# A change to a kernel

A Trainium2 kernel in raw Bass. Each change is traced through the code before it is run; then its result is given, and at the end why.

## The inputs

From the reference program:

~~~python
kernel_name = 'mk_xattn_ffn_d2_seqx_r4_218cd8'
~~~

The reference program's inputs, by name, type and shape:

~~~text
x: float32 [4, 1024, 256]
ctx_1024: float32 [4, 77, 256]
mask_SxS2_bk1: bool [1024, 77]
L0_xattn_W_q: float32 [256, 256]
L0_xattn_b_q: float32 [256]
L0_xattn_W_k: float32 [256, 256]
L0_xattn_b_k: float32 [256]
L0_xattn_W_v: float32 [256, 256]
L0_xattn_b_v: float32 [256]
L0_xattn_W_o: float32 [256, 256]
L0_xattn_b_o: float32 [256]
L0_ffn_Wg: float32 [256, 32]
L0_ffn_W1: float32 [32, 256, 128]
L0_ffn_W2: float32 [32, 128, 256]
L0_ffn_W3: float32 [32, 256, 128]
L0_ffn_Ws1: float32 [256, 256]
L0_ffn_Ws2: float32 [256, 256]
L0_ffn_Ws3: float32 [256, 256]
L1_xattn_Wq: float32 [256, 256]
L1_xattn_bq: float32 [256]
L1_xattn_Wk: float32 [256, 256]
L1_xattn_bk: float32 [256]
L1_xattn_Wv: float32 [256, 256]
L1_xattn_bv: float32 [256]
L1_xattn_We: float32 [256, 256]
L1_xattn_be: float32 [256]
L1_ffn_k0: bool [512, 1024]
L1_ffn_k1: bool [1024, 1024]
L1_ffn_k2: bool [1024, 256]
L1_ffn_s0: float32 []
L1_ffn_s1: float32 []
L1_ffn_s2: float32 []
~~~

## The kernel

This version passes the check below. Parts that the changes do not touch are left out, as marked.

~~~python
import math
from contextlib import ExitStack
import concourse.bass as bass
from concourse import mybir
F32, F32R = mybir.dt.float32, mybir.dt.float32r
BF16, F16 = mybir.dt.bfloat16, mybir.dt.float16
I32, U32, U8 = mybir.dt.int32, mybir.dt.uint32, mybir.dt.uint8
ALU = mybir.AluOpType
ACT = mybir.ActivationFunctionType
X_AXIS = mybir.AxisListType.X
ds = bass.ds
P = 128
BATCH, SEQ, D = 4, 1024, 256
KC = D // P
TOKENS = BATCH * SEQ
TILES = TOKENS // P
MT = 4
MACROS = TILES // MT
MW = MT * P
# ... lines 20 to 23 left out
GROUP = P // GROUPS
# ... lines 25 to 32 left out
EXPERTS, TOPK, HID = 32, 4, 128
CAP = 4 * TOKENS * TOPK // EXPERTS
ETILES = TOKENS * TOPK // P + EXPERTS
AHEAD = 8
REGION = CAP + P
SLOTS = EXPERTS * REGION
ROW = D + 3 * TOPK
NOWHERE = 2.0 ** 15
ROWBUFS = 4
# ... lines 42 to 50 stand in the diff
PAIRS = TILES // 2
PW = 2 * P
FIRST = 3
GBUFS = 4
# ... lines 55 to 59 left out
SECOND_LOAD = 84
# ... lines 61 to 63 left out
FEAT = 1024
FC = FEAT // P
# ... lines 66 to 68 left out
def every(eng, n, body, width=2):
    for u in range(width):
        body(u, u, 0)
    with eng.Fori(1, n // width - 1) as g:
# ... lines 73 to 80 left out
class Steps:
    def __init__(self, eng, sem, per=0):
        self.eng, self.sem, self.per, self.base, self.n = eng, sem, per, 0, 0
# ... lines 84 to 86 left out
    def done(self, ins):
        self.n += 1
        ins.then_inc(self.sem, 1)
        self.eng.wait_ge(self.sem, self.base + self.n)
def build(nc, a, out):
# ... lines 92 to 94 left out
    def sem(name):
        n_sem[0] += 1
        in_use.append(nc.alloc_semaphore(f"{name}_{n_sem[0]}"))
        return in_use[-1]
# ... lines 99 to 111 left out
    x_rows = nc.dram_tensor("x_rows", (SLOTS + P, ROW), F32, kind="Internal").ap()
    y_rows = nc.dram_tensor("y_rows", (TOKENS * TOPK, D), F32, kind="Internal").ap()
    X = always("X", [P, TILES, D])
    ident = always("ident", [P, P])
# ... lines 116 to 118 left out
    before = always("before", [P, P], BF16)
# ... lines 120 to 139 left out
    b0_flat, b1_flat, b2_flat = (b[:].rearrange("p c n -> p (c n)").bitcast(F32) for b in (B0, B1, B2))
    class Norm:
        def __init__(self, st, sem=sem):
# ... lines 143 to 146 left out
            self.summed, self.var_ready, self.var_eps, self.rstd_ready, self.held = (
                sem(n) for n in ("stats_summed", "var_ready", "var_eps", "rstd_ready", "held"))
# ... lines 149 to 178 left out
    def columns(sp, dst, row, loaded):
        turned = row.rearrange("(r o w) -> r w o", r=GROUPS, o=KC)
        with nc.allow_non_contiguous_dma(reason="one value of a bias to each partition"):
            for r in range(GROUPS):
                sp.dma_start(dst[r * GROUP:(r + 1) * GROUP, :], turned[r]).then_inc(loaded, 16)
# ... lines 184 to 194 left out
    class KeysValues:
        def __init__(self, st, carve, w, psK, psE):
# ... lines 197 to 210 left out
            self.k_in, self.v_in, self.bv_in, self.rows_in, self.k_ready, self.k_done, self.k_out, self.v_done, self.v_out = (
                sem(s) for s in ("k_in", "v_in", "bv_in", "bk_in", "k_ready", "k_done", "k_out", "v_done", "v_out"))
            self.v_stored, self.v_back, self.vs_blank, self.placed, self.v1_out, self.finished = (
                sem(s) for s in ("v_stored", "v_back", "vs_blank", "v_placed", "v1_out", "v_finished"))
            self.v_topped, self.v_turned, self.v_paired, self.v_spread, self.v_scaled, self.own_s = (
                sem(s) for s in ("v_topped", "v_turned", "v_paired", "v_spread", "v_scaled", "kv_own"))
# ... lines 217 to 268 left out
        def blanks(self, eng):
            eng.memset(self.VS[:, :, :, HD:VW], 1.0).then_inc(self.vs_blank, 1)
            eng.memset(KB[:, :, :, :, KEYS:KEYW], 0.0)
        def place_keys(self, eng):
            for o in range(KC):
                eng.wait_ge(self.k_out, o + 1)
# ... lines 275 to 278 left out
        def place_values(self, eng):
            eng.wait_ge(self.v_back, 16 * BATCH)
            for c in range(PCH):
                last = eng.tensor_tensor(
                    self.VC[:, :, 3 * c:3 * c + 3], self.VR[:, :, c].unsqueeze(2).to_broadcast([P, BATCH, 3, VW]),
                    head_of_pair[:, c, HEAD0[c]:HEAD0[c] + 3].unsqueeze(1).unsqueeze(3).to_broadcast(
                        [P, BATCH, 3, VW]), ALU.mult)
            last.then_inc(self.placed, 1)
# ... lines 287 to 293 left out
        def turn_top(self, pe):
            pe.wait_ge(self.v_topped, 1)
            pe.transpose(self.psE[0:1, 0:KEYS], self.v_top[:], ident[0:KEYS, 0:KEYS]).then_inc(self.v_turned, 1)
# ... lines 297 to 328 left out
    class Queries:
        def __init__(self, st, w):
# ... lines 331 to 339 left out
            self.q_in, self.bias_in, self.wq_ready = (sem(s) for s in ("q_in", "bias_in", "wq_ready"))
            self.shift_ready, self.xn_ready, self.turned, self.x_out, self.q_done, self.q_out = (
                sem(s) for s in ("shift_ready", "xn_ready", "turned", "x_out", "q_done", "q_out"))
# ... lines 343 to 370 left out
        def high(self, act, m):
# ... lines 372 to 374 left out
            act.activation(self.XT[m % 2][:], self.psX[m % 2][:], ACT.Copy).then_inc(self.x_out, 1)
# ... lines 376 to 382 left out
        def turn_in(self, pe, m):
# ... lines 384 to 386 left out
            turn(pe, self.XN[m % 2], self.psX[m % 2]).then_inc(self.turned, 1)
# ... lines 388 to 398 left out
    def front(w):
# ... lines 400 to 404 left out
        pair_i = space(st, "pair_i", [P, TILES, TOPK], I32)
        zero_v = space(st, "zero_v", [BATCH * HEADS, (KPAD - KEYS) * VW])
        psK = banks(st, "psK", [P, KC, MW])
        kv = KeysValues(st, lambda n, s: space(st, n, s)[:], w, [psK[:, 0], psK[:, 1]], psK[:, 0])
        ctx_in, mask_in, cleared, consts, ident_ready, zeroed, ctx_turned, ctx_out, side_ready = (sem(s) for s in (
            "ctx_in", "mask_in", "cleared", "consts", "ident_ready", "zeroed", "ctx_turned", "ctx_out", "side_ready"))
        x_in = [sem("x_in") for _ in range(MACROS)]
        x_flat = a["x"].rearrange("b s d -> (b s) d")
        with nc.Block() as block:
            @block.sync
            def _(sp):
# ... lines 416 to 420 left out
                kv.load(sp)
                q.load(sp)
                for m in range(1, MACROS):
# ... lines 424 to 428 left out
                kv.store(sp)
                sp.dma_start(x_rows[SLOTS:SLOTS + P, :], zero_row[:, 0:ROW]).then_inc(cleared, 16)
                sp.wait_ge(cleared, 32)
                kv.fetch(sp)
            @block.gpsimd
            def _(pool):
                ready = Steps(pool, consts)
                ready.done(pool.memset(ones[:], 1.0))
                pool.affine_select(out=ident[:], in_=ones[:], compare_op=ALU.is_equal, fill=0.0, base=0,
# ... lines 438 to 456 left out
                pool.iota(pair_i[:], pattern=[[P * TOPK, TILES], [1, TOPK]], base=0, channel_multiplier=TOPK)
# ... lines 458 to 460 left out
                kv.blanks(pool)
                q.power(pool, 1)
                q.power(pool, 2)
                pool.wait_ge(side_ready, 1)
# ... lines 465 to 472 stand in the diff
                dve.tensor_reduce(side_of_row[:], head_of_row[:].rearrange("p (r j) -> p j r", j=2), X_AXIS,
                                  ALU.add).then_inc(side_ready, 1)
                def stats(m):
# ... lines 476 to 479 left out
                for m in range(MACROS):
                    if m + 2 < MACROS:
                        stats(m + 2)
                    if m == 0:
# ... lines 484 to 487 left out
                        dve.tensor_scalar(minus_ident[:], ident[:], -1.0, None, ALU.mult)
                    if m == 0:
                        kv.values_out(dve)
                        kv.top(dve)
                    if m == 2:
                        kv.power(dve)
                    if m == 3:
                        kv.scale(dve)
# ... lines 496 to 498 left out
                    if m == 6:
                        kv.low(dve)
            @block.scalar
            def _(act):
# ... lines 503 to 507 left out
                kv.permute(act)
                q.apply(act, 0)
                kv.keys_out(act)
                q.high(act, 0)
                q.weights_high(act)
                q.apply(act, 1)
                for m in range(MACROS):
                    if m + 1 < MACROS:
                        q.high(act, m + 1)
# ... lines 517 to 523 stand in the diff
                pe.wait_ge(ident_ready, 1)
                pe.wait_ge(ctx_in, 16)
                for c in range(KC):
                    for b in range(BATCH):
                        last = pe.transpose(q.psQ[:, c, b * P:b * P + KEYS], ctx[:, b, c * P:(c + 1) * P],
                                            ident[0:KEYS, 0:KEYS])
                    last.then_inc(ctx_turned, 1)
                pe.wait_ge(ctx_out, KC)
                kv.keys(pe)
                q.turn_in(pe, 0)
                kv.values(pe)
                for m in range(MACROS):
                    if m + 1 < MACROS:
                        q.turn_in(pe, m + 1)
                    if m == 2:
                        kv.turn_top(pe)
                    if m == 3:
                        kv.spread(pe)
# ... lines 542 to 546 left out
    def outputs_of(p):
        return y_rows[p * PW * TOPK:(p + 1) * PW * TOPK, :].rearrange("(t p k) d -> p t (k d)", p=P, k=TOPK)
    def fetch_first(sp, fetched):
        for p in range(FIRST):
            sp.dma_start(first_rows(p), outputs_of(p)).then_inc(fetched[p], 16)
    class Feed:
        def __init__(self, st, w, fetched):
            self.w = w
            self.G = [space(st, "G", [P, 2, TOPK * D]) for _ in range(GBUFS)]
# ... lines 556 to 562 left out
            self.fetched = fetched + [sem("fetched") for _ in range(GBUFS)]
            self.q_in, self.bias_in, self.wq_ready = (sem(s) for s in ("q_in", "bias_in", "wq_ready"))
            self.halved, self.paired, self.summed, self.sum_own = (sem(s) for s in ("halved", "paired", "summed", "sum_own"))
            self.stats_out, self.var_ready, self.var_eps, self.rstd_ready, self.shift_ready = (
                sem(s) for s in ("stats_out", "var_ready", "var_eps", "rstd_ready", "shift_ready"))
            self.xn_ready, self.turned, self.x_out, self.q_done, self.q_out = (
                sem(s) for s in ("xn_ready", "turned", "x_out", "q_done", "q_out"))
        def due(self, t, k, first):
            p, rest = divmod(t - k, 2)
            return [p] if rest == 0 and first <= p < PAIRS else []
        def rows(self, p):
            return first_rows(p) if p < FIRST else self.G[(p - FIRST) % GBUFS][:]
        def landed(self, eng, p):
            if p < FIRST:
                eng.wait_ge(self.fetched[p], 16)
            else:
                eng.wait_ge(self.fetched[FIRST + (p - FIRST) % GBUFS], 16 * ((p - FIRST) // GBUFS + 1))
# ... lines 580 to 582 left out
        def fetch(self, sp):
            for p in range(FIRST, PAIRS):
                if p - GBUFS >= FIRST:
                    sp.wait_ge(self.summed, p - GBUFS + 1)
                sp.dma_start(self.rows(p), outputs_of(p)).then_inc(self.fetched[FIRST + (p - FIRST) % GBUFS], 16)
        def halve(self, pool, p):
            self.landed(pool, p)
            g, n = self.rows(p), p - FRONT + 1
# ... lines 591 to 670 left out
    def attend(w, masked, clear_outputs, load_ahead, tail=None, gate=None, fetched=None):
# ... lines 672 to 686 left out
        loaded, padded, scored, max_ready, shifted, expd, turned, hi_out, lo_out = (sem(s) for s in (
            "loaded", "padded", "scored", "max_ready", "shifted", "expd", "turned", "hi_out", "lo_out"))
        pv_done, rden_ready, normed, c_turned, c_out, y_done, added, biased, y_cleared, wo_scaled = (sem(s) for s in (
# ... lines 690 to 739 left out
        with nc.Block() as block:
            @block.sync
            def _(sp):
# ... lines 743 to 748 left out
                sp.dma_start(wo[:], w["wo"].rearrange("(c p) n -> p c n", p=P)).then_inc(loaded, 16)
                sp.dma_start(bo[:], w["bo"].rearrange("(o n) -> o n", o=1).to_broadcast([P, D])).then_inc(loaded, 16)
# ... lines 751 to 754 left out
                if clear_outputs:
                    y_flat = y_rows.rearrange("(p n) d -> p (n d)", p=P)
                    width, n = zero_row[:].shape[1], 16
                    for i in range(0, TOKENS * TOPK * D // P, n * width):
                        sp.dma_start(y_flat[:, i:i + n * width].rearrange("p (n w) -> p n w", w=width),
                                     zero_row[:].unsqueeze(1).to_broadcast([P, n, width])).then_inc(y_cleared, 16)
                    sp.wait_ge(y_cleared, 16 * (TOKENS * TOPK * D // P // (n * width)))
            @block.gpsimd
            def _(pool):
# ... lines 764 to 770 left out
                if feed:
                    for p in range(PAIRS + 1):
                        if p < PAIRS:
                            feed.power(pool, p)
                        if p == 1:
                            pool.wait_ge(loaded, 32)
# ... lines 777 to 782 left out
                else:
                    pool.wait_ge(loaded, 32)
# ... lines 785 to 789 left out
                if gate:
                    for m in range(MT - 1):
                        gate.power(pool, m)
                    def in_step(t, j):
                        if j == 0:
                            pool.wait_ge(normed, min(t - 1, TILES))
                        elif j == 1:
                            pool.wait_ge(max_ready, min(2 * t + 4, 2 * TILES))
                        elif j == 2:
                            pool.wait_ge(lo_out, min(NG * t + 2, NG * TILES))
                        else:
                            pool.wait_ge(pv_done, min(t, TILES))
                    for m in range(SCATTERED_EARLY):
                        half = MT * TOPK // 2
# ... lines 804 to 811 stand in the diff
                    dve.wait_ge(scored, 2 * t + h + 1)
                    if h == 0 and not below(t, 2):
                        dve.wait_ge(shifted, 2 * t - 2)
                    m = mx[u][:, h * HH:(h + 1) * HH].rearrange("p (r j) -> p r j", r=2)
# ... lines 816 to 885 left out
                dve.wait_ge(loaded, 32)
# ... lines 887 to 952 left out
            def _(pe):
                def scores(t, u):
# ... lines 955 to 964 left out
                    for c in range(KC):
                        for r in range(GROUPS):
                            rows = slice(r * GROUP, (r + 1) * GROUP)
# ... lines 968 to 1000 left out
                def turn_context(t, u):
# ... lines 1002 to 1004 left out
                    for c in range(KC):
                        last = pe.transpose(psM[:, c * P:(c + 1) * P],
                                            CX[u][:].rearrange("p h v -> p (h v)")[:, c * P:(c + 1) * P], ident[:])
# ... lines 1008 to 1073 left out
    class Gate:
        def __init__(self, st):
            def keep(n):
                return nc.alloc_semaphore(f"gate_{n}")
# ... lines 1078 to 1083 stand in the diff
            self.wg = in_b2("wg", [P, KC, EXPERTS])
            self.dl, self.el = (in_b2(n, [P, MT, EXPERTS]) for n in ("dl", "el"))
            self.mx, self.sm, self.rs = (in_b2(n, [P, MT]) for n in ("mx", "sm", "rs"))
            self.top = in_b2("top", [P, MT, 8])
            self.idx = in_b2("idx", [P, MT, 8], U32)
            self.slotf = in_b2("slotf", [P, MT, TOPK])
            self.hot = in_b2("hot", [P, MT, TOPK, EXPERTS // 2]).bitcast(BF16)
# ... lines 1091 to 1096 left out
            self.slot_s = [space(st, "slot_s", [P, MT * TOPK], I32) for _ in range(ROWBUFS)]
# ... lines 1098 to 1114 left out
        def all_rows(self, sp):
            sp.wait_ge(self.tails_st, 16 * EXPERTS)
            for b in range(ROWBUFS):
                sp.wait_ge(self.scattered[b], SCATTERS * len(range(b, MACROS, ROWBUFS)))
        def recycled(self, eng, m):
            if m >= ROWBUFS:
                eng.wait_ge(self.scattered[m % ROWBUFS], SCATTERS * (m // ROWBUFS))
# ... lines 1122 to 1137 left out
        def scatter(self, pool, m, lo, hi, in_step):
            pool.wait_ge(self.xn_ready, 2 * m + 2)
            pool.wait_ge(self.top_out, m + 1)
            pool.wait_ge(self.slots_s, m + 1)
            for i in range(lo, hi):
                in_step(i)
                pool.indirect_dma_start(
                    x_rows[:, :], bass.IndirectOffsetOnAxis(ap=self.slot_s[m % ROWBUFS][:, i:i + 1], axis=0),
                    self.rows[m % ROWBUFS][:, i // TOPK, :], None, bounds_check=SLOTS - 1, oob_is_err=False,
                ).then_inc(self.scattered[m % ROWBUFS], 16)
        def apply(self, act, m, h):
            u = m % 2
            act.wait_ge(self.off_ready, m + 1)
            if h == 0:
                self.recycled(act, m)
                act.activation(self.rows[m % ROWBUFS][:, :, D + TOPK:D + 2 * TOPK], pair_id[:, m * MT:(m + 1) * MT, :], ACT.Copy)
# ... lines 1154 to 1221 left out
        def index(self, dve, m):
# ... lines 1223 to 1227 left out
            self.own.done(dve.tensor_scalar(self.rows[m % ROWBUFS][:, :, D:D + TOPK], self.idx[:, :, 0:TOPK], 1.0, None, ALU.add))
        def mark(self, dve, m):
            self.own.done(dve.tensor_tensor(
                self.hot, self.rows[m % ROWBUFS][:, :, D:D + TOPK].unsqueeze(3).to_broadcast([P, MT, TOPK, EXPERTS]),
                self.name[:].unsqueeze(1).unsqueeze(1).to_broadcast([P, MT, TOPK, EXPERTS]), ALU.is_equal))
# ... lines 1233 to 1239 left out
        def limit(self, dve, m):
# ... lines 1241 to 1243 left out
            self.own.done(dve.scalar_tensor_tensor(out=self.pos, in0=self.pen, scalar=float(4 * SLOTS), in1=self.pos,
                                                   op0=ALU.mult, op1=ALU.add))
        def slots(self, dve, m):
            self.own.done(dve.tensor_tensor(self.prod, self.hot, self.pos.unsqueeze(2).to_broadcast(
                [P, MT, TOPK, EXPERTS]), ALU.mult))
# ... lines 1249 to 1251 left out
    class Tail:
        def __init__(self, norm, XN, name):
            self.norm, self.XN = norm, XN
            self.xn_ready, self.turned = sem(f"{name}_xn_ready"), sem(f"{name}_turned")
        def join(self, added, psS):
            self.added, self.psX = added, psS[:, 0:KC, :]
# ... lines 1258 to 1269 left out
        def turn_first(self, pe):
            pe.wait_ge(self.xn_ready, 1)
            turn(pe, self.XN, self.psX).then_inc(self.turned, 1)
    class LastTail(Tail):
        def __init__(self, norm, XN, XH, XL):
            super().__init__(norm, XN, "last")
            self.XH, self.XL = XH, XL
            self.x_hi, self.x_lo = sem("first_x_hi"), sem("first_x_lo")
        def vector(self, dve, t):
            self.statistics(dve, t)
            if t == 0:
                dve.wait_ge(self.x_hi, 1)
                dve.tensor_tensor(self.XL, self.psX, self.XH, ALU.subtract).then_inc(self.x_lo, 1)
        def scalar(self, act, t):
            if t == -1:
                act.wait_ge(self.turned, 1)
                act.activation(self.XH, self.psX, ACT.Copy).then_inc(self.x_hi, 1)
# ... lines 1287 to 1293 stand in the diff
        w1, w3 = gate.w1, b0_flat[:, 0:KC * SHID].rearrange("p (c n) -> p c n", c=KC)
        spread = gate.prod.rearrange("p t k e -> p (t k e)").rearrange("p (k u j) -> p k u j", k=2, u=2)
        tails_f, ntile = gate.tails_f, gate.ntile
        tails = space(st, "tails", [P, EXPERTS], I32)
# ... lines 1298 to 1301 left out
        psX = banks(st, "psX", [P, KC, MW])
# ... lines 1303 to 1305 left out
        psL = psX[:, 0, 0:MT * EXPERTS].rearrange("p (t e) -> p t e", e=EXPERTS)
        gate.psC = psR[:, 0:(MT + 1) * EXPERTS].rearrange("p (t e) -> p t e", e=EXPERTS)
# ... lines 1308 to 1310 left out
        homes = dict(wk=early, wv=early, WK=early, KT=early, VS=late, VR=late, VC=third, bk=late,
                     bv=carver(plan_all[:].rearrange("p k j -> p (k j)").bitcast(F32)))
        kv = KeysValues(st, lambda n, s: homes[n](n, s), next_w, [psX[:, 0], psX[:, 1]],
                        psR[:, 384:512])
        h_done, silu_s, hs_s, z_done, z_added, w2_in, plan_s, plan_spread, plan_read, w3_in = (
            sem(s) for s in ("h_done", "silu", "hs", "z_done", "z_added", "w2_in", "plan_ready", "plan_spread", "plan_read", "w3_in"))
        tails_s, tails_st = sem("tails_ready"), gate.tails_st
        own_s, plan_own = sem("own"), sem("plan_own")
        GATED = list(range(GATED_EARLY, MACROS))
# ... lines 1320 to 1322 left out
        with nc.Block() as block:
            @block.sync
            def _(sp):
                sp.dma_start(w3, a["ws3"].rearrange("(c p) n -> p c n", p=P)).then_inc(w3_in, 16)
                sp.dma_start(w2[:], a["ws2"].rearrange("(c p) n -> p c n", p=P)).then_inc(w2_in, 16)
                kv.load(sp)
                kv.store(sp)
                kv.fetch(sp)
                def down(m):
                    sp.wait_ge(h_done, (m + 1) * 2 * KC)
                    load_down(sp, 2 * m, 2)
                    load_down(sp, EXPERTS // 2 + 2 * m, 2)
# ... lines 1335 to 1337 left out
                regs = [sp.alloc_register(f"tail_{n}") for n in range(LOADS)]
                for e in range(0, EXPERTS, LOADS):
                    sp.reg_load(regs, tails[0:1, e:e + LOADS])
                    for n in range(LOADS):
                        row = sp.snap(regs[n], min_val=(e + n) * REGION, max_val=(e + n) * REGION + CAP)
# ... lines 1343 to 1348 stand in the diff
                def in_step(n):
                    b, j = divmod(n - 3, STEPS)
                    if n < 3:
                        return
                    if j in (0, 1, 4, 5):
                        pool.wait_ge(h_done, min(4 * b + (1, 2, 0, 0, 3, 4)[j], 4 * MACROS))
                    elif j in (2, 3) and b:
# ... lines 1356 to 1363 stand in the diff
                def plan():
                    own = Steps(dve, plan_own)
                    own.done(dve.scalar_tensor_tensor(out=counts[:], in0=expert_id[:], scalar=-float(REGION), in1=gate.base[:],
                                                      op0=ALU.mult, op1=ALU.add))
                    own.done(dve.tensor_scalar(tails_f, counts[:], float(CAP), None, ALU.min))
                    dve.scalar_tensor_tensor(out=tails[:], in0=expert_id[:], scalar=float(REGION), in1=tails_f,
                                             op0=ALU.mult, op1=ALU.add).then_inc(tails_s, 1)
                    own.done(dve.tensor_scalar(nt_i[0][:], counts[:], float(CAP), float(P - 1), ALU.min, ALU.add))
# ... lines 1372 to 1389 left out
                    own.done(dve.tensor_scalar(aj[:], aj[:], float(SLOTS), None, ALU.min))
                    for k, v in enumerate((ej, aj)):
                        for u in range(2):
                            last = dve.tensor_scalar(spread[:, k, u, :], ident[:], v[:, u:u + 1], None, ALU.mult)
                    last.then_inc(plan_s, 1)
                def plan_out():
                    dve.wait_ge(plan_spread, 1)
                    dve.wait_ge(kv.v_out, 2)
                    dve.tensor_copy(plan_all[:], psR[:].rearrange("p (k j) -> p k j", k=2))
                    dve.tensor_scalar(own_f[:], psR[:, 0:ETILES], 1.0, None, ALU.add).then_inc(plan_read, 1)
# ... lines 1400 to 1405 left out
                def add_shared(m):
                    for h in range(2):
                        dve.wait_ge(z_done, m * 2 + h + 1)
                        x = X[:, ds(m * MT + 2 * h, 2), :]
                        dve.tensor_tensor(x, x, psZ[h][:], ALU.add).then_inc(z_added, 1)
                def body(b):
# ... lines 1412 to 1416 left out
                    if b == KEYS_AT + 2:
                        kv.values_out(dve)
                    if b == PLAN_AT + 1:
                        plan_out()
                    if b == TOP_AT:
                        kv.power(dve)
                    if b == TOP_AT + 1:
                        kv.scale(dve)
# ... lines 1425 to 1446 left out
            def _(act):
# ... lines 1448 to 1452 left out
                def rest_out(m):
                    act.wait_ge(gate.turned, 2 * m + 2)
                    act.activation(QT[:, :, m * MW:(m + 1) * MW], psX[:], ACT.Copy).then_inc(gate.xt_out, 2)
# ... lines 1456 to 1458 left out
                for b in range(MACROS):
# ... lines 1460 to 1464 left out
                    if b == KEYS_AT:
                        kv.permute(act)
                    silu(b, 1)
                    if b + TURNED_EARLY < MACROS:
                        rest_out(b + TURNED_EARLY)
                    if b == KEYS_AT:
                        kv.keys_out(act)
                    if b == TOP_AT + 2:
                        kv.high(act)
            @block.tensor
            def _(pe):
                def up(m, o):
                    for j, (w, loaded) in enumerate(((w1, gate.w1_in), (w3, w3_in))):
                        if m == 0 and o == 0:
                            pe.wait_ge(loaded, 16)
# ... lines 1480 to 1488 left out
                def rest_in(m):
                    pe.wait_ge(gate.l_shift, GATED[m - TURNED_EARLY] + 1)
                    for h in range(2):
                        gate.turn(pe, m, h, psX[:, :, h * MW // 2:(h + 1) * MW // 2])
# ... lines 1493 to 1504 left out
                for b in range(MACROS):
# ... lines 1506 to 1512 left out
                    if b == TOP_AT:
                        pe.wait_ge(plan_read, 1)
                        kv.turn_top(pe)
                    if b == TOP_AT + 1:
                        kv.spread(pe)
                    up(b, 1)
                    if b == KEYS_AT + 1:
                        kv.values(pe)
                    if b + TURNED_EARLY < MACROS:
# ... lines 1522 to 1529 left out
                                  stop=True).then_inc(plan_spread, 1)
                    if b == KEYS_AT:
                        pe.wait_ge(gate.l_shift, MACROS)
# ... lines 1533 to 1539 stand in the diff
        both = [space(st, "both", [P, HALF, 2, TOPK]) for _ in range(2)]
        to_gate = [space(st, "to_gate", [P, HALF, 2]) for _ in range(2)]
        pair = [space(st, "pair", [P, HALF], I32) for _ in range(2)]
        XT = [space(st, "XT", [P, KC, P]) for _ in range(2)]
# ... lines 1544 to 1546 left out
        YB = [space(st, "YB", [P, D]) for _ in range(AHEAD)]
        psX = [banks(st, "psX", [P, KC, P]) for _ in range(2)]
        psH = [banks(st, "psH", [P, 2 * HID]) for _ in range(2)]
        psT = [banks(st, "psT", [P, P]) for _ in range(2)]
# ... lines 1551 to 1557 stand in the diff
        w2 = W2.rearrange("p e n -> p (e n)")
        binary.place(st)
        with nc.Block() as block:
            @block.sync
            def _(sp):
                regs = [sp.alloc_register(f"first_row_{n}") for n in range(AHEAD)]
                def fetch(j, u, g):
# ... lines 1565 to 1581 stand in the diff
            @block.gpsimd
            def _(pool):
                def body(j, u, g):
                    pool.wait_ge(y_out, j + 1)
                    pool.indirect_dma_start(
                        y_rows[:, :], bass.IndirectOffsetOnAxis(ap=pair[u // HALF][:, u % HALF:u % HALF + 1], axis=0),
                        YB[u][:], None, bounds_check=TOKENS * TOPK - 1, oob_is_err=False).then_inc(stored[u], 16)
                for j in range(ETILES):
                    body(j, j % AHEAD, j // AHEAD)
            @block.scalar
            def _(act):
                def turned_out(j, v):
# ... lines 1594 to 1596 left out
                    act.activation(XT[v][:], psX[v][:], ACT.Copy).then_inc(xt_out, 1)
                turned_out(0, 0)
                turned_out(1, 1)
                def body(j, u, g):
# ... lines 1601 to 1604 left out
                    if not from_end(j, ETILES, 2):
                        turned_out(j + 2, u % 2)
                    if j in CONVERT_AT:
                        binary.convert(act, CONVERT_AT.index(j))
                for j in range(ETILES):
                    body(j, j % AHEAD, j // AHEAD)
            @block.vector
# ... lines 1612 to 1618 stand in the diff
                    own.done(dve.tensor_tensor(mine[h][:], rows[:, :, D:D + TOPK],
                                               own_f[:, ds(j, HALF)].unsqueeze(2).to_broadcast([P, HALF, TOPK]),
                                               ALU.is_equal))
                    own.done(dve.tensor_tensor(both[h][:], rows[:, :, D + TOPK:].rearrange("p t (b k) -> p t b k", b=2),
                                               mine[h][:].unsqueeze(2).to_broadcast([P, HALF, 2, TOPK]), ALU.mult))
                    own.done(dve.tensor_reduce(to_gate[h][:], both[h][:], X_AXIS, ALU.add))
                    if not below(j, AHEAD):
                        for i in range(HALF):
                            dve.wait_ge(stored[h * HALF + i], g * 16)
                    own.done(dve.tensor_scalar(pair[h][:], to_gate[h][:, :, 0], NOWHERE, None, ALU.add))
                    dve.sem_inc(met, 1)
                def y_store(j, u, g):
                    dve.wait_ge(y_done, j + 1)
                    if g is not None:
                        dve.wait_ge(stored[u], g * 16)
                    dve.tensor_scalar(YB[u][:], psY[u % 2][:], to_gate[u // HALF][:, u % HALF, 1:2], None,
                                      ALU.mult).then_inc(y_out, 1)
                def body(j, u, g):
                    if u % HALF == 2:
                        meta(j - 2, u // HALF, g)
# ... lines 1639 to 1648 left out
                    if not below(j, 2):
                        y_store(j - 2, (u - 2) % AHEAD, None if below(j, AHEAD + 2) else (g if u >= 2 else g - 1))
                    if j == CONVERT_AT[0] - 2:
                        binary.lines(dve)
                    if j in SUBTRACT_AT:
                        binary.difference(dve, SUBTRACT_AT.index(j))
                for j in range(ETILES):
                    body(j, j % AHEAD, j // AHEAD)
                dve.wait_ge(h_turned, ETILES)
                dve.tensor_copy(HT[1][:], psT[1][:]).then_inc(ht_out, 1)
                for k in (2, 1):
                    y_store(ETILES - k, AHEAD - k, ETILES // AHEAD - 1)
            @block.tensor
            def _(pe):
                pe.wait_ge(w_loaded[0], w_loaded[1])
                def turn_x(j, u, g):
                    pe.wait_ge(gathered[u], g * 16 + 16)
# ... lines 1666 to 1672 stand in the diff
                    pe.reg_load(regs[j // EXPERT_LOADS % 2], plan_all[0:1, 0, j:j + EXPERT_LOADS])
                def expert(j):
                    return pe.snap(regs[j // EXPERT_LOADS % 2][j % EXPERT_LOADS], min_val=0, max_val=EXPERTS - 1)
                def up(j, v, e):
# ... lines 1677 to 1679 left out
                    for c in range(KC):
                        last = pe.matmul(psH[v][:], XT[v][:, c], w13[c][:, ds(e * (2 * HID), 2 * HID)],
                                         start=c == 0, stop=c == KC - 1)
                    last.then_inc(h_done, 1)
                def turn_h(j, v):
# ... lines 1685 to 1687 left out
                    pe.transpose(psT[v][:], HB[v][:], ident[:]).then_inc(h_turned, 1)
                def down(j, v, e):
# ... lines 1690 to 1692 left out
                    pe.matmul(psY[v][:], HT[v][:], w2[:, ds(e * D, D)], start=True, stop=True).then_inc(y_done, 1)
# ... lines 1694 to 1696 left out
                def body(j, u, g):
                    up(j, u % 2, expert(j))
                    if j % EXPERT_LOADS == LOAD_AT and j + EXPERT_LOADS < ETILES:
# ... lines 1700 to 1704 left out
                    if not from_end(j, ETILES, 2):
                        turn_x(j + 2, (u + 2) % AHEAD, g + 1 if u >= AHEAD - 2 else g)
                for j in range(ETILES):
                    body(j, j % AHEAD, j // AHEAD)
                turn_h(ETILES - 1, 1)
                down(ETILES - 2, 0, expert(ETILES - 2))
                down(ETILES - 1, 1, expert(ETILES - 1))
        st.close()
    class BinaryWeights:
        PIECE = FEAT // 2
        def place(self, st):
            self.k1 = space(st, "k1", [P, FC, FEAT], U8)
            flat = self.k1[:].rearrange("p c n -> p (c n)")
            self.k0 = flat[:, 0:2 * KC * FEAT].rearrange("p (c n) -> p c n", c=2 * KC)
            self.k2 = flat[:, 2 * KC * FEAT:2 * KC * FEAT + FC * D].rearrange("p (c n) -> p c n", c=FC)
            self.s3 = space(st, "s3", [P, 3])
            self.small = [space(st, n, [P, 3]) for n in ("negative", "positive", "sign", "twice", "size")]
            self.shrunk = space(st, "shrunk", [P, 2])
# ... lines 1723 to 1741 stand in the diff
            own.done(dve.tensor_scalar(neg[:], self.s3[:], 0.0, -1.0, ALU.is_lt, ALU.mult))
            own.done(dve.tensor_tensor(sign[:], pos[:], neg[:], ALU.add))
            own.done(dve.tensor_scalar(twice[:], sign[:], 2.0, None, ALU.mult))
            own.done(dve.tensor_tensor(size[:], self.s3[:], twice[:], ALU.mult))
            own.done(dve.tensor_tensor(scale[:], size[:, 0:1], size[:, 1:2], ALU.mult))
            own.done(dve.tensor_scalar(scale[:], scale[:], self.s3[:, 2:3], 1.0 / SHRINK, ALU.mult, ALU.mult))
            dve.tensor_scalar(self.shrunk[:, 0:1], twice[:, 1:2], SHRINK, None, ALU.mult)
            dve.tensor_scalar(self.shrunk[:, 1:2], sign[:, 1:2], -SHRINK, None, ALU.mult).then_inc(self.lines_s, 1)
# ... lines 1750 to 1756 stand in the diff
            if i == 0:
                act.wait_ge(self.lines_s, 1)
            if c < FC:
                act.activation(B1[:, c, n], self.k1[:, c, n], ACT.Identity, scale=self.shrunk[:, 0:1],
                               bias=self.shrunk[:, 1:2]).then_inc(self.w1_out, 1)
            elif c < FC + KC:
                c -= FC
                act.wait_ge(self.diff_s, i - 2 * FC + 1)
                act.activation(B0[:, c, n], B0[:, c, n], ACT.Copy, scale=self.small[3][:, 0:1])
            else:
                c = 2 * (i - 2 * (FC + KC))
                act.activation(B2[:, c:c + 2, :], self.k2[:, c:c + 2, :], ACT.Identity, scale=self.line[:, 0:1],
                               bias=self.line[:, 1:2])
    def ffn(norm, XN, XH, XL, W0, W1, W2, scale):
        st = ExitStack()
        H = [[space(st, "H", [P, FC, MW], F16) for _ in range(2)] for _ in range(2)]
        OUT = [space(st, "OUT", [P, MT, D]) for _ in range(2)]
        psX = banks(st, "psX", [P, KC, MW])
        psA = [banks(st, "psA", [P, MW]) for _ in range(4)]
        psB = banks(st, "psB", [P, MT, D])
        xn_ready, turned, x_hi, x_lo, done, hi, lo, summed, final = (sem(n) for n in (
            "xn_ready", "turned", "x_hi", "x_lo", "product_done", "high_out", "low_out", "out_summed", "final"))
        stored = [sem("stored") for _ in range(2)]
        G = 2 * FC
        TURN_AT, SPLIT_AT = 2, 4
        with nc.Block() as block:
            @block.gpsimd
            def _(pool):
                every(pool, MACROS, lambda m, u, g: None if below(m, 2) else norm.power(pool, m, u))
            @block.vector
            def _(dve):
                def split_low(m):
                    dve.wait_ge(x_hi, m + 1)
                    dve.tensor_tensor(XL[:], psX[:], XH[:], ALU.subtract).then_inc(x_lo, 1)
                def relu_low(m, layer, o):
                    k = layer * FC + o
# ... lines 1793 to 1795 left out
                def finish(m, u, g):
                    dve.wait_ge(summed, m + 1)
                    if g is not None:
                        dve.wait_ge(stored[u], g * 16)
                    dve.scalar_tensor_tensor(out=OUT[u][:], in0=psB[:], scalar=scale[:, 0:1],
                                             in1=X[:, ds(m * MT, MT), :], op0=ALU.mult, op1=ALU.add).then_inc(final, 1)
                dve.sem_inc(xn_ready, 1)
                dve.sem_inc(x_lo, 1)
                def body(m, u, g):
                    last = isinstance(m, int) and m == MACROS - 1
                    for o in range(FC):
# ... lines 1807 to 1812 left out
                    for o in range(FC):
# ... lines 1814 to 1816 left out
                        if o == SPLIT_AT and not from_end(m, MACROS, 2):
                            norm.stats(dve, m + 2, u)
                every(dve, MACROS, body)
                finish(MACROS - 1, 1, MACROS // 2 - 1)
            @block.scalar
            def _(act):
                def split_high(m):
                    act.wait_ge(turned, m + 1)
                    act.activation(XH[:], psX[:], ACT.Copy).then_inc(x_hi, 1)
# ... lines 1826 to 1841 left out
            def _(pe):
# ... lines 1843 to 1862 left out
                def turn_in(m):
# ... lines 1864 to 1866 left out
                    turn(pe, XN, psX).then_inc(turned, 1)
                def rows_out(m):
                    if not below(m, 1):
                        pe.wait_ge(final, m)
                    for t in range(MT):
                        n = 0
                        for c in range(FC):
                            if t == 0:
                                pe.wait_ge(lo, m * G + FC + c + 1)
                            for part in range(2):
                                last = pe.matmul(psB[:, t, :], H[1][part][:, c, t * P:(t + 1) * P], W2[:, c, :],
                                                 start=n == 0, stop=n == 2 * FC - 1)
# ... lines 1879 to 1881 left out
                def body(m, u, g):
                    for o in range(FC):
                        column(m, o, o, W0, (XH, XL), KC, lambda c: pe.wait_ge(x_lo, m + 1))
                    for o in range(FC):
                        column(m, FC + o, o, W1, H[0], FC, lambda c: pe.wait_ge(lo, m * G + c + 1) if c > FC - 4 else None)
                        if o == TURN_AT and not (isinstance(m, int) and m == MACROS - 1):
                            turn_in(m + 1)
                    rows_out(m)
                every(pe, MACROS, body)
            @block.sync
            def _(sp):
                def body(m, u, g):
                    sp.wait_ge(final, m + 1)
                    sp.sem_inc(norm.held, 1)
                    sp.dma_start(out_rows[ds(m * MW, MW), :].rearrange("(t p) d -> p t d", p=P),
                                 OUT[u][:]).then_inc(stored[u], 16)
                every(sp, MACROS, body)
                for u in range(2):
                    sp.wait_ge(stored[u], 16 * MACROS // 2)
        st.close()
    out_rows = out.rearrange("b s d -> (b s) d")
    with whole:
        names = ("wq", "bq", "wk", "bk", "wv", "bv", "wo", "bo")
        layer0, layer1 = ({k: a[f"l{n}_{k}"] for k in names} for n in range(2))
        front(layer0)
        moe = ExitStack()
        W13 = [space(moe, "W13", [P, EXPERTS, 2 * HID]) for _ in range(KC)]
        W2 = qt_flat.rearrange("p (e n) -> p e n", e=EXPERTS)
        counts = space(moe, "counts", [P, EXPERTS])
        plan_all = space(moe, "plan_all", [P, 2, 2 * P], I32)
        own_f = space(moe, "own_f", [P, ETILES])
        w_loaded = nc.alloc_semaphore("experts_weights_loaded")
        fetched = [nc.alloc_semaphore(f"first_outputs_{p}") for p in range(FIRST)]
        def load_up(sp):
            for c in range(KC):
                for j, n in enumerate(("w1", "w3")):
                    sp.dma_start(W13[c][:, :, j * HID:(j + 1) * HID],
                                 a[n][:, c * P:(c + 1) * P, :].rearrange("e p h -> p e h")).then_inc(w_loaded, 16)
        def load_down(sp, e, n):
            sp.dma_start(W2[:, e:e + n], a["w2"][e:e + n].rearrange("e h d -> h e d")).then_inc(w_loaded, 16)
        gating = ExitStack()
# ... lines 1923 to 1931 stand in the diff
        norm = Norm(last, lambda n: nc.alloc_semaphore(f"last_{n}"))
        XN = space(last, "XN", [P, MT, D])
        XH, XL = (space(last, n, [P, KC, MW], F16) for n in ("XH", "XL"))
        attend(layer1, False, False, None, LastTail(norm, XN[:], XH[:], XL[:]), fetched=fetched)
# ... lines 1936 to 1938 left out
_INS = {
# ... lines 1940 to 1946 left out
    "k0": "L1_ffn_k0", "k1": "L1_ffn_k1", "k2": "L1_ffn_k2",
# ... lines 1948 to 1966 left out
~~~

## The check

Each version is built for the chip and then run in the instruction-level simulator with its race detector on. The run must end, and the outputs must be finite and agree with the reference within bounds. A version can fail by a data race, a semaphore race, a deadlock, NaN or inf, wrong values, a read of memory that it has not written, or a refusal by the build. The simulator fills memory that was never written with NaN and refuses most reads of bytes that still belong to an earlier tile.

## Change 1, to the kernel above

~~~diff
--- before.py
+++ after.py
@@ -42,9 +42,8 @@
 SCATTERS = 16 * MT * TOPK
 GATED_EARLY, SCATTERED_EARLY, TURNED_EARLY = 6, 4, 7
 DRAIN = 3
-CUT = 8
 TURN_AT, LOGITS_AT, PICK_AT, MARK_AT, RANKS_AT, SLOTS_AT, SCATTER_AT = 8, 9, 12, 13, 14, 16, 17
-STEPS = 7
+STEPS = 8
 KEYS_AT = 1
 HALF = AHEAD // 2
 LOADS = 8
@@ -465,8 +464,7 @@
                 kv.place_keys(pool)
                 for m in range(3, MACROS):
                     q.power(pool, m)
-                    if m == 5:
-                        kv.place_values(pool)
+                kv.place_values(pool)
             @block.vector
             def _(dve):
                 dve.wait_ge(consts, 3)
@@ -517,7 +515,7 @@
                     if m + 2 < MACROS:
                         q.apply(act, m + 2)
                     q.out(act, m)
-                    if m == 5:
+                    if m == 6:
                         kv.high(act)
             @block.tensor
             def _(pe):
@@ -804,8 +802,6 @@
                         gate.scatter(pool, m, 0, half, lambda i: in_step(m * MT + SCATTER_AT + i // MT, i % MT))
                         gate.power(pool, m + MT - 1)
                         gate.scatter(pool, m, half, MT * TOPK, lambda i: in_step(m * MT + SCATTER_AT + i // MT, i % MT))
-                    gate.scatter(pool, SCATTERED_EARLY, 0, CUT, lambda i: in_step(
-                        SCATTERED_EARLY * MT + SCATTER_AT + i // MT, i % MT))
             @block.vector
             def _(dve):
                 def maximum(t, u, h):
@@ -1078,6 +1074,7 @@
             in_b1, in_b2 = carver(b1_flat), carver(b2_flat)
             self.rows = [in_b1("rows", [P, MT, ROW]) for _ in range(ROWBUFS - 1)]
             self.rows.append(space(st, "rows", [P, MT, ROW])[:])
+            self.first = b1_flat[:, 0:AHEAD * ROW].rearrange("p (j d) -> p j d", j=AHEAD)
             self.prod = in_b1("prod", [P, MT, TOPK, EXPERTS])
             self.pos, self.pen = (in_b1(n, [P, MT, EXPERTS]) for n in ("pos", "pen"))
             self.tails_f, self.ntile = (in_b1(n, [P, EXPERTS]) for n in ("tails_f", "ntile"))
@@ -1287,7 +1284,7 @@
         def tensor(self, pe, t):
             if t == -1:
                 self.turn_first(pe)
-    def route(gate, counts, plan_all, own_f, next_w, load_down):
+    def route(gate, counts, plan_all, own_f, next_w, load_down, gathered):
         st = ExitStack()
         SG, HS = (space(st, n, [P, KC, MW]) for n in ("SG", "HS"))
         w2 = space(st, "w2", [P, KC, D])
@@ -1343,6 +1340,13 @@
                         sp.dma_start(x_rows[ds(row, P), :], zero_row[:, 0:ROW]).then_inc(tails_st, 16)
                 for m in range(PLAN_AT, MACROS):
                     down(m)
+                sp.wait_ge(plan_read, 1)
+                regs = [sp.alloc_register(f"first_tile_{u}") for u in range(AHEAD)]
+                sp.reg_load(regs, plan_all[0:1, 1, 0:AHEAD])
+                gate.all_rows(sp)
+                for u in range(AHEAD):
+                    row = sp.snap(regs[u], min_val=0, max_val=SLOTS)
+                    sp.dma_start(gate.first[:, u, :], x_rows[ds(row, P), :]).then_inc(gathered[u], 16)
             @block.gpsimd
             def _(pool):
                 kv.blanks(pool)
@@ -1356,8 +1360,7 @@
                         pool.wait_ge(z_done, 2 * b + j - 3)
                 gate.power(pool, MACROS - 1)
                 for m in range(SCATTERED_EARLY, MACROS):
-                    first = CUT if m == SCATTERED_EARLY else 0
-                    gate.scatter(pool, m, first, MT * TOPK, lambda i: in_step((m - SCATTERED_EARLY) * MT * TOPK + i - CUT))
+                    gate.scatter(pool, m, 0, MT * TOPK, lambda i: in_step((m - SCATTERED_EARLY) * MT * TOPK + i))
             @block.vector
             def _(dve):
                 gate.own = Steps(dve, own_s)
@@ -1533,7 +1536,7 @@
                         kv.keys(pe)
                 shared_out(MACROS - 1)
         st.close()
-    def experts(W13, W2, w_loaded, plan_all, own_f, binary, gate, fetched):
+    def experts(W13, W2, w_loaded, plan_all, own_f, binary, gate, fetched, gathered):
         st = ExitStack()
         XG = space(st, "XG", [P, AHEAD, ROW])
         mine = [space(st, "mine", [P, HALF, TOPK]) for _ in range(2)]
@@ -1551,7 +1554,7 @@
         psY = [banks(st, "psY", [P, D]) for _ in range(2)]
         turned, xt_out, h_done, silu_s, h_out, h_turned, ht_out, y_done, y_out = (sem(s) for s in (
             "turned", "xt_out", "h_done", "silu", "h_out", "h_turned", "ht_out", "y_done", "y_out"))
-        gathered, stored = ([sem(s) for _ in range(AHEAD)] for s in ("gathered", "stored"))
+        stored = [sem("stored") for _ in range(AHEAD)]
         met, meta_own = (sem(s) for s in ("met", "meta_own"))
         META_STEPS = 4
         w13 = [w[:].rearrange("p e n -> p (e n)") for w in W13]
@@ -1565,17 +1568,18 @@
                     if u == 0:
                         sp.reg_load(regs, plan_all[0:1, 1, j:j + AHEAD])
                     row = sp.snap(regs[u], min_val=0, max_val=SLOTS)
-                    if g:
+                    if g > 1:
                         sp.wait_ge(turned, j - AHEAD + 1)
                         sp.wait_ge(met, 2 * g + u // HALF - 1)
                     sp.dma_start(XG[:, u, :], x_rows[ds(row, P), :]).then_inc(gathered[u], 16)
-                gate.all_rows(sp)
-                for j in range(ETILES):
+                for j in range(AHEAD, ETILES):
                     fetch(j, j % AHEAD, j // AHEAD)
                     if j == AHEAD:
-                        binary.load_first(sp)
-                    if j == SECOND_LOAD:
-                        binary.load_second(sp)
+                        binary.load_scales(sp)
+                    if j - AHEAD - 1 in range(FC):
+                        binary.load_first(sp, j - AHEAD - 1)
+                    if j - SECOND_LOAD in range(3 * KC):
+                        binary.load_second(sp, j - SECOND_LOAD)
                 for u in range(AHEAD):
                     sp.wait_ge(stored[u], 16 * ETILES // AHEAD)
                 fetch_first(sp, fetched)
@@ -1612,7 +1616,7 @@
             def _(dve):
                 own = Steps(dve, meta_own, META_STEPS)
                 def meta(j, h, g):
-                    rows = XG[:, h * HALF:(h + 1) * HALF, :]
+                    rows = (XG if g else gate.first)[:, h * HALF:(h + 1) * HALF, :]
                     own.tile(2 * g + h)
                     for i in range(HALF):
                         dve.wait_ge(gathered[h * HALF + i], g * 16 + 16)
@@ -1666,7 +1670,7 @@
                     if not below(j, 2):
                         pe.wait_ge(xt_out, j - 1)
                     for c in range(KC):
-                        last = pe.transpose(psX[u % 2][:, c], XG[:, u, c * P:(c + 1) * P], ident[:])
+                        last = pe.transpose(psX[u % 2][:, c], (XG if g else gate.first)[:, u, c * P:(c + 1) * P], ident[:])
                     last.then_inc(turned, 1)
                 regs = [[pe.alloc_register(f"expert_{k}_{n}") for n in range(EXPERT_LOADS)] for k in range(2)]
                 def load_experts(j):
@@ -1723,19 +1727,25 @@
             self.line = space(st, "line", [P, 2])
             self.loaded, self.loaded_second, self.own_s, self.lines_s, self.diff_s, self.w1_out = (sem(s) for s in (
                 "binary_loaded", "binary_loaded_second", "binary_own", "lines_ready", "k0_difference", "w1_out"))
-        def load_first(self, sp):
+        def load_scales(self, sp):
             for n in range(3):
                 sp.dma_start(self.s3[:, n:n + 1], a[f"s{n}"].rearrange("(o n) -> o n", o=1).to_broadcast(
                     [P, 1])).then_inc(self.loaded, 16)
-            sp.dma_start(self.k1[:], a["k1"].rearrange("(c p) n -> p c n", p=P)).then_inc(self.loaded, 16)
-        def load_second(self, sp):
-            sp.wait_ge(self.w1_out, 2 * FC)
-            for k, n in ((self.k0, "k0"), (self.k2, "k2")):
-                sp.dma_start(k, a[n].rearrange("(c p) n -> p c n", p=P)).then_inc(self.loaded_second, 16)
+        def load_first(self, sp, c):
+            sp.dma_start(self.k1[:, c, :], a["k1"][c * P:(c + 1) * P, :]).then_inc(self.loaded, 16)
+        def load_second(self, sp, i):
+            if i == 0:
+                sp.wait_ge(self.w1_out, 2 * FC)
+            if i < 2 * KC:
+                sp.dma_start(self.k0[:, i, :], a["k0"][i * P:(i + 1) * P, :]).then_inc(self.loaded_second, 16)
+            else:
+                c, n = (i - 2 * KC) * FC // KC, FC // KC
+                sp.dma_start(self.k2[:, c:c + n, :], a["k2"][c * P:(c + n) * P, :].rearrange(
+                    "(c p) n -> p c n", p=P)).then_inc(self.loaded_second, 16)
         def lines(self, dve):
             neg, pos, sign, twice, size = self.small
             own = Steps(dve, self.own_s)
-            dve.wait_ge(self.loaded, 64)
+            dve.wait_ge(self.loaded, 16 * (3 + FC))
             dve.memset(self.line[:, 0:1], 2.0)
             dve.memset(self.line[:, 1:2], -1.0)
             dve.tensor_scalar(pos[:], self.s3[:], 0.0, None, ALU.is_gt)
@@ -1750,7 +1760,7 @@
         def difference(self, dve, i):
             c, n = i // 2, slice(i % 2 * self.PIECE, (i % 2 + 1) * self.PIECE)
             if i == 0:
-                dve.wait_ge(self.loaded_second, 32)
+                dve.wait_ge(self.loaded_second, 16 * 3 * KC)
             dve.tensor_tensor(B0[:, c, n], self.k0[:, c, n], self.k0[:, KC + c, n], ALU.subtract).then_inc(self.diff_s, 1)
         def convert(self, act, i):
             c, n = i // 2, slice(i % 2 * self.PIECE, (i % 2 + 1) * self.PIECE)
@@ -1923,9 +1933,10 @@
         gate = Gate(gating)
         attend(layer0, True, True, load_up, gate=gate)
         retire()
-        route(gate, counts, plan_all, own_f, layer1, load_down)
+        gathered = [sem("gathered") for _ in range(AHEAD)]
+        route(gate, counts, plan_all, own_f, layer1, load_down, gathered)
         gating.close()
-        experts(W13, W2, (w_loaded, 16 * (2 * KC + 2 * MACROS)), plan_all, own_f, BinaryWeights(), gate, fetched)
+        experts(W13, W2, (w_loaded, 16 * (2 * KC + 2 * MACROS)), plan_all, own_f, BinaryWeights(), gate, fetched, gathered)
         moe.close()
         retire()
         last = ExitStack()
~~~

### Trace

1. The diff in order.
 - Constants: `CUT` goes, `STEPS` becomes 8.
 - Front, Pool: `place_values` moves after the last `q.power`. Front, ACT: `kv.high` moves from m 5 to m 6.
 - Attend, Pool: the partial scatter of macro 4 goes.
 - Gate: new view `first` over `b1_flat[:, 0:AHEAD * ROW]`.
 - Route: new argument `gathered`. SP gains a wait on `plan_read`, a register load, `all_rows` and 8 loads into `gate.first`. Pool scatters macro 4 whole.
 - Experts: `gathered` comes from outside, `fetch` runs from j = 8 and waits only for g > 1, and `meta` and `turn_x` read `gate.first` when g = 0.
 - BinaryWeights: loads split into pieces, with thresholds 176 and 96.
 - Main: `gathered` is allocated after `retire()` and before `route`.

2. Front. Can the moves form a cycle? Pool now runs power 3..7 and then `place_values`, which waits `v_back` at 64, fed by SP. Power 7 needs the statistics that DVE makes at m = 5 by `stats(m + 2)`. ACT reaches `kv.high` after `q.out(act, 6)`, and DVE reaches `kv.low` last in its m = 6 trip. The bodies and DVE's lines 496 to 498 are left out. On the printed order, nothing before `kv.low` on DVE needs it to be finished, so no cycle shows.

3. Scatter pacing. Macros 4..7 give n = 0..63. At n = 3, b, j = 0, 0 and h_done is awaited at 1. At n = 35, b, j = 4, 0, so 17. At n = 63, b, j = 7, 4, so min(28 + 3, 32) = 31, which is reachable. The z_done wait reaches 2 * 7 + 3 - 3 = 14 of 16. Values j = 6 and 7 wait for nothing extra. Does an earlier step need the removed scatter of macro 4? `recycled` for m = 4..7 asks for 256 * 1, which macros 0..3 supply in attend. This pacing closes.

4. Bytes of `first`. ROW = 256 + 12 = 268, so `first` spans 8 * 268 = 2144 floats. Each `rows` buffer takes 4 * 268 = 1072, and `rows` is carved first, so `first` covers rows[0] and rows[1] exactly. Their last readers are the scatters of macros 4 and 5. `all_rows` waits for `scattered[b]` at 256 * 2 = 512 and for the tails. The loads into `first` follow those waits on SP, so the WAR on B1 and the RAW on `x_rows` both close. `prod`, reused as `spread`, begins beyond, at 3216. The carvers in lines 1308 to 1310 are left out.

5. The plan registers. `plan_all` is copied by DVE before the instruction that raises `plan_read`, and SP waits for `plan_read` before `reg_load`. Registers 0..7 of row 1 give rows at most SLOTS, and `x_rows` has SLOTS + P rows, so `ds(row, P)` stays in bounds.

6. B1 is rewritten by `binary.convert`. Could ACT overwrite `first` while PE or DVE still reads it? Piece 0 waits `lines_s`, raised after DVE's `wait_ge(self.loaded, 16 * (3 + FC))` = 176. That total needs the load of c = 7, issued at j = 16 after `fetch(16)`, which waited `turned` at 9 and `met` at 3. Turned 9 means tiles 0..7 have been transposed; met 3 means both g = 0 `meta` calls are over. The chain orders the overwrite. DVE reaches met 3 in body 10; `CONVERT_AT` is left out, so its distance from that cannot be checked.

7. Second load. j = 84..89 gives i = 0..5: k0 pieces 0..3, then k2 from c = 0 and c = 4, four each. Six DMAs give 96 = 16 * 3 * KC. The `w1_out` wait at i = 0 precedes all of them on SP. All the increments are awaited only as the total, so the shared semaphore is sound here.

8. XG slots. For j = 8..15, g = 1, and XG has not been used, so no WAR on data needs a wait. For j = 16, met is 2 * 2 + 0 - 1 = 3, the g = 1 `meta`. The data side closes.

9. The semaphores of those same loads. Take u = 0. Route's SP issues `sp.dma_start(gate.first[:, u, :], ...)` with `.then_inc(gathered[u], 16)` and nothing in route waits for it. In experts, `fetch(8, 0, 1)` skips both waits because of `if g > 1:` and issues the load of XG[:, 0] with `.then_inc(gathered[u], 16)`. Before the change, `if g:` made tile 8 wait `turned` at 1, and tile 0's transpose had itself waited `gathered[0]` at 16, so the first load had landed before the second was issued.

10. Does anything else separate them? The printed SP lines between the two are the end of route's block, `reg_load` and `snap`; none waits `gathered`. The block's end cannot be taken to wait for SP's loads: in `ffn` the code adds `sp.wait_ge(stored[u], ...)` itself for SP's own stores before the block ends. Issue from one queue is no order either: the Trainium skill's page on DMA says that completion is not FIFO per issuing engine and that two DMAs in flight on one semaphore can satisfy a wait with mixed increments.

11. Consequence. `turn_x(0, 0, 0)` waits `gathered[0]` at 16, as does `meta(0, 0, 0)`. With two loads outstanding, the 16 can be made partly of increments from the load into XG, so the wait does not prove that `gate.first` has landed. The same holds for all eight slots. The later wait at 32 needs both loads and is sound.

12. Weighing. The pacing, aliasing, thresholds and B1 overwrite close on printed lines. The open fault is the wait at 16 on a semaphore that two unordered DMAs raise. The race detector should name it as a semaphore race, even if timing lets the first load land early; the possible stale read of `first` is its consequence. A pass would need the checker to treat the two same-queue loads, or the block boundary, as ordered. The forecast is a semaphore race on `gathered`.

Verdict before the run: it fails with a semaphore race (chance of passing: 27 in 100).

### Result

The version failed with a semaphore race.

~~~text
SemaphoreRace: PE (I-11700) waits for semaphore $100 gathered_180 >= 16, which can be met by SP (I-5577) (incremented it to 16) and also by SP (I-6549) (incremented it to 32): on hardware the wait may pass after either.
~~~

## Trying a fix

Steps 9 to 11 found it: `gathered_180` is slot 0. The first increment, to 16, is route's load into `gate.first`; SP I-6549, to 32, is `fetch(8, 0, 1)`, and PE's wait at 16 is `turn_x`. The second issue needs the first load's completion; all eight slots share the slip.

~~~diff
--- before.py
+++ after.py
@@ -1569,4 +1569,6 @@
                         sp.reg_load(regs, plan_all[0:1, 1, j:j + AHEAD])
                     row = sp.snap(regs[u], min_val=0, max_val=SLOTS)
+                    if g == 1:
+                        sp.wait_ge(gathered[u], 16)
                     if g > 1:
                         sp.wait_ge(turned, j - AHEAD + 1)
~~~

Each g = 1 load is now issued only after its slot reached 16, so its increment follows the ones that PE and DVE count. Eight waits are added, each on a load already issued by SP, so they close no cycle. For g = 2, `turned` and `met` already cover the waits at 32. The left-out `CONVERT_AT` and `SUBTRACT_AT`, against the later binary loads, could hide a deadlock; that risk is modest. Chance of passing: 84 in 100.

The patched version passed the check.

The pass confirms that one wait per slot orders the g = 1 increment behind the one counted at 16; the patched version was not run on a chip. This cures the fault. Its cost is that SP holds a slot's second load, and what stands behind it on SP, until the slot's first load has landed. "`gathered_180` is slot 0" is not shown: the message names no slot, and the number 180 rests on left-out lines, so `fetch(8, 0, 1)` is the example of step 9.

## Why change 1 failed

The deciding rule is the message's: a wait for a count must not be reachable by an increment ordered neither after the wait nor after the increments that it counted. The Trainium skill's page on DMA agrees: with two DMAs in flight on one semaphore, 16 can be a mix of their engines' increments. A chip can therefore be harmed: PE or DVE could read stale `gate.first` (not run). Before the change, the waits on `turned` and on `met` each put a slot's second load after its first had landed.

The trace in hindsight. Step 9 decided it, and steps 10 and 11 carry the cause. One statement in step 10 is false: "The printed SP lines between the two are the end of route's block, `reg_load` and `snap`". For u = 0 the seven loads of u = 1 to 7 also stand there, though none waits on `gathered`. Step 10 also inferred that the block's end does not wait for SP's loads; the result bears that out. Step 2 and the `CONVERT_AT` doubt in step 6 rested on left-out lines; the patched version keeps those edits, so the simulator accepts them. Step 11's stale read is closed in the patched version, because SP issues the second load of a slot only after the first has raised `gathered[u]` to 16.

To carry over. When the wait before a reissued DMA is relaxed or the first load is moved elsewhere, check that each semaphore still has only one DMA in flight, unless each wait counts all the DMAs that can then be in flight on it; same-queue issue order does not separate two loads that raise it.
